# Rescheduling of the layer-norm rsqrt and apply steps across GpSimd and Vector in a hand-synchronised attention-style FFN plus MoE kernel

A Trainium2 kernel in raw Bass, reviewed for correctness before it was run.

## The reference

~~~python
import numpy as np
import jax
import jax.numpy as jnp
def _softmax(x, axis=-1):
    return jax.nn.softmax(x, axis=axis)
def _gelu(x):
    return jax.nn.gelu(x, approximate=True)
def _silu(x):
    return jax.nn.silu(x)
def _sigmoid(x):
    return jax.nn.sigmoid(x)
def _layernorm(x, axis=-1, eps=1e-05):
    m = jnp.mean(x, axis=axis, keepdims=True)
    v = jnp.var(x, axis=axis, keepdims=True)
    return (x - m) / jnp.sqrt(v + eps)
def _scatter_add(tgt, idx, src, axis=0):
    return tgt.at[idx].add(src)
def _segment_sum(src, seg, n):
    return jax.ops.segment_sum(src, seg, n)
kernel_name = 'mk_xattn_ffn_d1_seqx_r8_ead616'
def setup_inputs(seed: int=0):
    np.random.seed(seed)
    _w = jnp.asarray
    def _rec_inputs():
        import jax
        import jax.numpy as jnp
        _rk = jax.random.key(seed)
        x = -0.000125 + 0.9999 * jax.random.normal(jax.random.fold_in(_rk, 1), (4, 256, 256), jnp.float32)
        _lenS = 256 - jax.random.randint(jax.random.fold_in(_rk, 7), (4,), 0, max(1, 256 // 4) + 1, jnp.int32)
        _lenS2 = 256 - jax.random.randint(jax.random.fold_in(_rk, 8), (4,), 0, max(1, 256 // 4) + 1, jnp.int32)
        itok_BxS_13_99985 = jax.random.randint(jax.random.fold_in(_rk, 11), (4, 256), 13, 99986, jnp.int32)
        _ctx_2048P = jax.random.normal(jax.random.fold_in(_rk, 12), (4, 16, 256), jnp.float32)
        _ctx_2048c = jax.random.dirichlet(jax.random.fold_in(_rk, 512), 0.3 * jnp.ones((16,), jnp.float32), (4, 256))
        _ctx_2048t = jnp.einsum('bsk,bkd->bsd', _ctx_2048c, _ctx_2048P)
        _ctx_2048t = _ctx_2048t * jax.lax.rsqrt(jnp.mean(jnp.square(_ctx_2048t)) + 1e-12) * 0.953939
        ctx_2048 = 6.82029e-06 + 0.0200006 * (_ctx_2048t + 0.3 * jax.random.normal(jax.random.fold_in(_rk, 612), (4, 256, 256), jnp.float32))
        return (x, itok_BxS_13_99985, ctx_2048)
    x, itok_BxS_13_99985, ctx_2048 = _rec_inputs()
    def _L0_xattn_setup():
        import jax, jax.numpy as jnp
        import numpy as np
        B, S, D = (4, 512, 256)
        E = 4
        F = 1024 // E
        VOCAB = 12500
        key = jax.random.key(seed)
        k1, k2, k3, k4, k5 = jax.random.split(key, 5)
        hidden_states = jax.random.normal(k1, (B, S, D), dtype=jnp.float32)
        token_ids = jax.random.randint(k2, (B, S), 0, VOCAB, dtype=jnp.int64)
        Wg = jax.random.normal(k3, (E, F, D), dtype=jnp.float32) * 0.02
        Wu = jax.random.normal(k4, (E, F, D), dtype=jnp.float32) * 0.02
        Wd = jax.random.normal(k5, (E, D, F), dtype=jnp.float32) * 0.02
        return {'hidden_states': hidden_states, 'token_ids': token_ids, 'Wg': Wg, 'Wu': Wu, 'Wd': Wd}
    _L0_xattn_all = _L0_xattn_setup()
    _L0_xattn_in = {k: v for k, v in _L0_xattn_all.items() if k in ()}
    del _L0_xattn_all
    def _L0_ffn_setup():
        import jax, jax.numpy as jnp
        import numpy as np
        TOP_K = 2
        ROUTE_SCALE = 1.0
        key = jax.random.key(seed)
        ks = jax.random.split(key, 8)
        B, S, D = (4, 256, 256)
        E, I = (8, 176)
        SI = 2 * I
        s = lambda d: 1.0 / np.sqrt(d)
        return {'x': jax.random.normal(ks[0], (B, S, D), jnp.float32), 'gate_w': jax.random.normal(ks[1], (E, D), jnp.float32) * s(D), 'w1': jax.random.normal(ks[2], (E, I, D), jnp.float32) * s(D), 'w2': jax.random.normal(ks[3], (E, D, I), jnp.float32) * s(I), 'w3': jax.random.normal(ks[4], (E, I, D), jnp.float32) * s(D), 'sw1': jax.random.normal(ks[5], (SI, D), jnp.float32) * s(D), 'sw2': jax.random.normal(ks[6], (D, SI), jnp.float32) * s(SI), 'sw3': jax.random.normal(ks[7], (SI, D), jnp.float32) * s(D)}
    _L0_ffn_all = _L0_ffn_setup()
    _L0_ffn_in = {k: v for k, v in _L0_ffn_all.items() if k in ('gate_w', 'w1', 'w2', 'w3', 'sw1', 'sw2', 'sw3')}
    del _L0_ffn_all
    return {'x': x, 'itok_BxS_13_99985': itok_BxS_13_99985, 'ctx_2048': ctx_2048, 'L0_ffn_gate_w': _L0_ffn_in['gate_w'], 'L0_ffn_w1': _L0_ffn_in['w1'], 'L0_ffn_w2': _L0_ffn_in['w2'], 'L0_ffn_w3': _L0_ffn_in['w3'], 'L0_ffn_sw1': _L0_ffn_in['sw1'], 'L0_ffn_sw2': _L0_ffn_in['sw2'], 'L0_ffn_sw3': _L0_ffn_in['sw3']}
def reference(x, itok_BxS_13_99985, ctx_2048, L0_ffn_gate_w, L0_ffn_w1, L0_ffn_w2, L0_ffn_w3, L0_ffn_sw1, L0_ffn_sw2, L0_ffn_sw3):
    import jax
    import jax.numpy as jnp
    def _L0_xattn_ref(hidden_states, token_ids, Wg, Wu, Wd):
        import jax, jax.numpy as jnp
        import numpy as np
        B, S, D = (4, 512, 256)
        E = 4
        F = 1024 // E
        VOCAB = 12500
        tokens_per_expert = VOCAB // E
        tid = jnp.clip(token_ids, 0, VOCAB - 1)
        expert_ids = jnp.minimum(tid // tokens_per_expert, E - 1)
        out = jnp.zeros_like(hidden_states)
        for e in range(E):
            g = jax.nn.silu(jnp.einsum('bsd,fd->bsf', hidden_states, Wg[e]))
            u = jnp.einsum('bsd,fd->bsf', hidden_states, Wu[e])
            y = jnp.einsum('bsf,df->bsd', g * u, Wd[e])
            out = jnp.where((expert_ids == e)[..., None], y, out)
        return out
    def _L0_ffn_ref(x, gate_w, w1, w2, w3, sw1, sw2, sw3):
        import jax, jax.numpy as jnp
        import numpy as np
        TOP_K = 2
        ROUTE_SCALE = 1.0
        B, S, D = x.shape
        E = gate_w.shape[0]
        xt = x.reshape(-1, D)
        T = xt.shape[0]
        scores = jax.nn.softmax((xt @ gate_w.T).astype(jnp.float32), axis=-1)
        top_w, top_idx = jax.lax.top_k(scores, TOP_K)
        top_w = (top_w * ROUTE_SCALE).astype(x.dtype)
        dense_w = jnp.zeros((T, E), x.dtype).at[jnp.arange(T)[:, None], top_idx].add(top_w)
        y = jnp.zeros_like(xt)
        for e in range(E):
            h = jax.nn.silu(xt @ w1[e].T) * (xt @ w3[e].T)
            y = y + dense_w[:, e:e + 1] * (h @ w2[e].T)
        z = jax.nn.silu(xt @ sw1.T) * (xt @ sw3.T) @ sw2.T
        return (y + z).reshape(B, S, D)
    x = x + _L0_xattn_ref(_layernorm(x, axis=-1), itok_BxS_13_99985, ctx_2048, ctx_2048, ctx_2048)
    x = x + _L0_ffn_ref(_layernorm(x, axis=-1), L0_ffn_gate_w, L0_ffn_w1, L0_ffn_w2, L0_ffn_w3, L0_ffn_sw1, L0_ffn_sw2, L0_ffn_sw3)
    return x
_drawn_inputs = setup_inputs
def setup_inputs(seed=0):
    import zlib
    import numpy as np
    out = dict(_drawn_inputs(seed))
    spreads = {}
    factors = {}
    for name, (base, spread) in spreads.items():
        noise = np.random.default_rng([zlib.crc32(name.encode()), seed]).standard_normal(out[name].shape)
        drawn = base * np.exp(spread * noise) if base else spread * noise
        out[name] = jnp.asarray(drawn.astype(out[name].dtype))
    for name, factor in factors.items():
        out[name] = (out[name] * factor).astype(out[name].dtype)
    return out
~~~

## The kernel before

This version deadlocked:

~~~text
DeadlockException: Deadlock detected!
simulate(): machine quiescent with 29 timeline(s) still parked — deadlock:
  core 0 I-1386: parked on DeviceAcquire { device: Engine { engine: PE, component: WAIT_STAGE }, role: OTHER, parts: DeviceParts { mask: 65535, mode: 0 } }
  core 0 I-1386: parked on SemWait { wait: SyncWait { sync_type: semaphore, id: 144, ant_name: Some("hid_los"), wait_mode: sem_ge_imm, wait_value: Some(11), wait_reg: None }, receive_overhead_ns: 29 }
  core 0 I-1387: parked on DeviceAcquire { device: Engine { engine: PE, component: WAIT_STAGE }, role: OTHER, parts: DeviceParts { mask: 65535, mode: 0 } }
  core 0 I-1388: parked on DeviceAcquire { device: Engine { engine: PE, component: WAIT_STAGE }, role: OTHER, parts: DeviceParts { mask: 65535, mode: 0 } }
  core 0 I-1389: parked on DeviceAcquire { device: Engine { engine: PE, component: WAIT_STAGE }, role: OTHER, parts: DeviceParts { mask: 65535, mode: 0 } }
  core 0 I-1390: parked on DeviceAcquire { device: Engine { engine: PE, component: WAIT_STAGE }, role: OTHER, parts: DeviceParts { mask: 65535, mode: 0 } }
  core 0 I-1391: parked on DeviceAcquire { device: Engine { engine: PE, component: WAIT_STAGE }, role: OTHER, parts: DeviceParts { mask: 65535, mode: 0 } }
  core 0 I-1392: parked on DeviceAcquire { device: Engine { engine: PE, component: WAIT_STAGE }, role: OTHER, parts: DeviceParts { mask: 65535, mode: 0 } }
[cut]
~~~

~~~python
from contextlib import ExitStack
import concourse.bass as bass
from concourse import mybir
P = 128
T, D = 1024, 256
KD = D // P
HALVES = 2
TH = T // HALVES
TT = TH // P
EA = 4
FA = 256
IDS_PER_EXPERT = 12500 // EA
EB, IB = 8, 176
SHARED = 2 * IB
SHARED_TILES = -(-SHARED // P)
ROUTED_TILES = EB * IB // P
TILES_B = SHARED_TILES + ROUTED_TILES
WCOLS = 2 * KD * P + D
EPS = 1e-5
E_FLOAT = 2.718281828459045
TILES_A = EA * FA // P
STEPS_A = HALVES * TILES_A
STEPS_B = HALVES * TILES_B
STEPS = STEPS_A + STEPS_B
LAG_A = 2
RAW = 4
TOP = 2
B0 = STEPS_A
LN1B = dict(stats=0, apply=3, turn=5, copy=6)
LN2A = dict(stats=9, apply=11, turn=12, copy=13)
LN2B = dict(stats=B0 + 2, apply=B0 + 4, turn=B0 + 6, copy=B0 + 6)
ROUTE = [dict(gate=14, logits=14, weights=B0, turn=B0 + 1),
         dict(gate=B0 + 8, logits=B0 + 9, weights=B0 + 11, turn=B0 + 12)]
OUT_A = B0 + TILES_B + 1
W_LO_IN_A = 8
F32 = mybir.dt.float32
F32R = mybir.dt.float32r
I32 = mybir.dt.int32
U32 = mybir.dt.uint32
ALU = mybir.AluOpType
ACT = mybir.ActivationFunctionType
AX_X = mybir.AxisListType.X
def build(nc, x, tok, ctx_t, gate_t, w_b, consts, sel, out):
    x_tiles = x.rearrange("(t p) d -> p t d", p=P)
    out_tiles = out.rearrange("(t p) d -> p t d", p=P)
    with ExitStack() as ctx:
        def sb(name, shape, dt=F32):
            return ctx.enter_context(nc.sbuf_tensor(name, shape, dt))
        def bank(name):
            return ctx.enter_context(nc.psum_tensor(name, [P, 512], F32))
        def sem(name):
            return ctx.enter_context(nc.semaphore(name))
        xt = sb("xt", [P, HALVES * TT, D])
        ids = sb("ids", [P, T])
        cst = sb("cst", [P, P + TT * EB])
        ident = cst[:, 0:P]
        iota = cst[:, P:P + TT * EB].rearrange("p (t e) -> p t e", t=TT)
        sel_r = sb("sel_r", [P, ROUTED_TILES * P], F32R)
        c_raw = sb("c_raw", [P, EA, KD * D])
        c_hi = sb("c_hi", [P, EA, KD * D], F32R)
        c_lo = sb("c_lo", [P, EA, KD * D], F32R)
        w_raw = sb("w_raw", [P, RAW, WCOLS])
        w_hi = sb("w_hi", [P, TILES_B, WCOLS], F32R)
        w_lo = sb("w_lo", [P, TILES_B, WCOLS], F32R)
        sel_raw = w_raw[:, 0:2, :].rearrange("p a n -> p (a n)")[:, 0:ROUTED_TILES * P]
        g_raw = sb("g_raw", [P, KD, EB])
        g_hl = sb("g_hl", [P, KD, 2 * EB], F32R)
        stat = sb("stat", [P, TT, 6])
        mv = sb("mv", [P, TT, 2])
        var_eps = sb("var_eps", [P, TT])
        rstd = sb("rstd", [P, TT])
        power = sb("power", [P, TT])
        base_e = sb("base_e", [P, TT, EB])
        hn = sb("hn", [P, TT, D])
        ht_hi = [sb(f"ht_hi{s}", [P, KD, T], F32R) for s in range(2)]
        ht_lo = [sb(f"ht_lo{s}", [P, KD, T], F32R) for s in range(2)]
        tm = sb("tm", [P, 2, TH])
        sg = sb("sg", [P, 2, TH])
        hb = sb("hb", [P, 2, TH])
        ids_raw = hb[:, :, :].rearrange("p a n -> p (a n)").bitcast(I32)
        h_hi = [sb(f"h_hi{s}", [P, TH], F32R) for s in range(3)]
        h_lo = [sb(f"h_lo{s}", [P, TH], F32R) for s in range(3)]
        logit = sb("logit", [P, TT, EB])
        lmax = sb("lmax", [P, TT])
        lsub = sb("lsub", [P, TT, EB])
        lexp = sb("lexp", [P, TT, EB])
        lsum = sb("lsum", [P, TT])
        lrec = sb("lrec", [P, TT])
        score = sb("score", [P, TT, EB])
        top_w = sb("top_w", [P, TT, 8])
        top_i = sb("top_i", [P, TT, 8], U32)
        top_if = sb("top_if", [P, TT, TOP])
        hit = sb("hit", [P, TOP, TT, EB])
        part = sb("part", [P, TOP, TT, EB])
        dense = sb("dense", [P, TT, EB])
        dense_hl = sb("dense_hl", [P, TT, P])
        dense_r = sb("dense_r", [P, TT, EB], F32R)
        dense_t = [sb(f"dense_t{h}", [P, TH], F32R) for h in range(HALVES)]
        work = [bank(f"work{b}") for b in range(4)]
        acc = [bank(f"acc{b}") for b in range(4)]
        x_in = [sem(f"x_in{i}") for i in range(2 * HALVES)]
        ids_in, cst_in, sel_in, g_in = sem("ids_in"), sem("cst_in"), sem("sel_in"), sem("g_in")
        c_in = [sem(f"c_in{e}") for e in range(EA)]
        w_in = [sem(f"w_in{s}") for s in range(RAW)]
        out_done = sem("out_done")
        fills = sem("fills")
        resid = sem("resid")
        stats, moments, vars_ready = sem("stats"), sem("moments"), sem("vars_ready")
        rstds, normed = sem("rstds"), sem("normed")
        turned = sem("turned")
        ht_his, ht_los = sem("ht_his"), sem("ht_los")
        ids_step, ids_ready = sem("ids_step"), sem("ids_ready")
        c_his, c_los, w_his, w_los = sem("c_his"), sem("c_los"), sem("w_his"), sem("w_los")
        sel_ready, g_his, g_los = sem("sel_ready"), sem("g_his"), sem("g_los")
        up_a = sem("up_a")
        up_b = sem("up_b")
        spread = sem("spread")
        masked = sem("masked")
        weighted = sem("weighted")
        silus, hiddens = sem("silus"), sem("hiddens")
        hid_his, hid_los = sem("hid_his"), sem("hid_los")
        downs = sem("downs")
        gated = sem("gated")
        route = sem("route")
        shifted, exps = sem("shifted"), sem("exps")
        dense_ready, dense_turned, dense_copied = sem("dense_ready"), sem("dense_turned"), sem("dense_copied")
        first_pairs = sem("first_pairs")
        results = sem("results")
        block = ctx.enter_context(nc.Block())
        def half_a(n):
            return n // TILES_A
        def half_b(n):
            return (n - B0) // TILES_B
        def tile_b(n):
            return (n - B0) % TILES_B
        def routed(n):
            return n >= B0 and tile_b(n) >= SHARED_TILES
        def routed_before(n):
            return sum(routed(m) for m in range(B0, n))
        def f32(ap):
            return ap.bitcast(F32)
        @block.sync
        def _(sp):
            for i in range(2):
                sp.dma_start(xt[:, 2 * i:2 * i + 2, :], x_tiles[:, 2 * i:2 * i + 2, :]).then_inc(x_in[i], 16)
            sp.dma_start(c_raw[:, 0, :], ctx_t[0]).then_inc(c_in[0], 16)
            for i in range(2, 4):
                sp.dma_start(xt[:, 2 * i:2 * i + 2, :], x_tiles[:, 2 * i:2 * i + 2, :]).then_inc(x_in[i], 16)
            for e in range(1, EA):
                sp.dma_start(c_raw[:, e, :], ctx_t[e]).then_inc(c_in[e], 16)
            sp.dma_start(sel_raw, sel).then_inc(sel_in, 16)
            for g in range(TILES_B):
                if g == 0:
                    sp.wait_ge(sel_ready, 1)
                if g >= RAW:
                    sp.wait_ge(w_los, g - RAW + 1)
                sp.dma_start(w_raw[:, g % RAW, :], w_b[g]).then_inc(w_in[g % RAW], 16)
            for h in range(HALVES):
                for b in range(2):
                    sp.wait_ge(results, 2 * h + b + 1)
                    sp.dma_start(out_tiles[:, TT * h + 2 * b:TT * h + 2 * b + 2, :],
                                 xt[:, TT * h + 2 * b:TT * h + 2 * b + 2, :]).then_inc(out_done, 16)
            sp.wait_ge(out_done, 16 * 2 * HALVES)
        @block.gpsimd
        def _(pool):
            pool.memset(power[:, :], -0.5).then_inc(fills, 1)
            pool.memset(base_e[:, :, :], E_FLOAT).then_inc(fills, 1)
            pool.memset(dense_hl[:, :, :], 0.0).then_inc(fills, 1)
            pool.wait_ge(fills, 3)
            def rsqrt(n):
                pool.wait_ge(vars_ready, n + 1)
                if n >= 1:
                    pool.wait_ge(normed, TT * n)
                pool.tensor_tensor(rstd[:, :], var_eps[:, :], power[:, :], ALU.pow).then_inc(rstds, 1)
            def exponent(h):
                pool.wait_ge(shifted, h + 1)
                pool.tensor_tensor(lexp[:, :, :], base_e[:, :, :], lsub[:, :, :], ALU.pow).then_inc(exps, 1)
            def weights_lo(g):
                pool.wait_ge(w_his, g + 1)
                pool.tensor_tensor(w_lo[:, g, :], w_raw[:, g % RAW, :], f32(w_hi[:, g, :]),
                                   ALU.subtract).then_inc(w_los, 1)
            rsqrt(0)
            for e in range(EA):
                pool.wait_ge(c_his, e + 1)
                pool.tensor_tensor(c_lo[:, e, :], c_raw[:, e, :], f32(c_hi[:, e, :]),
                                   ALU.subtract).then_inc(c_los, 1)
            for n in range(STEPS_A):
                pool.wait_ge(hid_his, n + 1)
                if n >= 3:
                    pool.wait_ge(downs, n - 2)
                pool.tensor_tensor(h_lo[n % 3][:, :], hb[:, n % 2, :], f32(h_hi[n % 3][:, :]),
                                   ALU.subtract).then_inc(hid_los, 1)
                if n == LN1B["stats"] + 1:
                    rsqrt(1)
                if n == LN2A["stats"] + 1:
                    rsqrt(2)
                if n % 2 == 1 and n // 2 < W_LO_IN_A:
                    weights_lo(n // 2)
                if n == ROUTE[0]["logits"]:
                    exponent(0)
            rest = list(range(W_LO_IN_A, TILES_B))
            weights_lo(rest[0])
            weights_lo(rest[1])
            rsqrt(3)
            for g in rest[2:]:
                weights_lo(g)
            exponent(1)
        @block.scalar
        def _(act):
            act.dma_start(ids_raw, tok.partition_broadcast(P)).then_inc(ids_in, 16)
            act.dma_start(cst[:, :], consts).then_inc(cst_in, 16)
            act.dma_start(g_raw[:, :, :], gate_t).then_inc(g_in, 16)
            nc.scalar.preload_act_table(ACT.Silu)
            def ctx_hi(e):
                act.wait_ge(c_in[e], 16)
                act.activation(c_hi[:, e, :], c_raw[:, e, :], ACT.Copy).then_inc(c_his, 1)
            def turn_hi(n, k, src):
                s, h = n // 2, n % 2
                act.wait_ge(turned, KD * n + k + 1)
                act.activation(ht_hi[s][:, k, TH * h:TH * h + TH], src[:, :], ACT.Copy).then_inc(ht_his, 1)
            def dense_copy(h):
                act.wait_ge(dense_turned, h + 1)
                act.activation(dense_t[h][:, :], work[3][:, :], ACT.Copy).then_inc(dense_copied, 1)
            split_at = [2 * g for g in range(W_LO_IN_A)] + [B0 + g for g in range(TILES_B - W_LO_IN_A)]
            ctx_hi(0)
            for k in range(KD):
                turn_hi(0, k, work[2 + k])
            for e in range(1, EA):
                ctx_hi(e)
            act.wait_ge(sel_in, 16)
            act.activation(sel_r[:, :], sel_raw, ACT.Copy).then_inc(sel_ready, 1)
            for n in range(STEPS):
                if n < B0:
                    act.wait_ge(masked, n + 1)
                    src = tm[:, n % 2, :]
                else:
                    act.wait_ge(up_a, n + 1)
                    src = work[0][:, :]
                if n >= 2:
                    act.wait_ge(hiddens, n - 1)
                act.activation(sg[:, n % 2, :], src, ACT.Silu).then_inc(silus, 1)
                if n == LN1B["copy"]:
                    for k in range(KD):
                        turn_hi(1, k, work[2 + k])
                if n == LN2A["copy"]:
                    for k in range(KD):
                        turn_hi(2, k, work[2 + k])
                act.wait_ge(hiddens, n + 1)
                if n >= 3:
                    act.wait_ge(downs, n - 2)
                act.activation(h_hi[n % 3][:, :], hb[:, n % 2, :], ACT.Copy).then_inc(hid_his, 1)
                if n in split_at:
                    g = split_at.index(n)
                    act.wait_ge(w_in[g % RAW], 16 * (g // RAW + 1))
                    act.activation(w_hi[:, g, :], w_raw[:, g % RAW, :], ACT.Copy).then_inc(w_his, 1)
                for k in range(KD):
                    if n == LN2B["copy"] + k:
                        turn_hi(3, k, work[3])
                for h in range(HALVES):
                    if n == ROUTE[h]["turn"]:
                        dense_copy(h)
        @block.vector
        def _(dve):
            def norm_stats(n, b):
                h = n % 2
                if n < 2:
                    dve.wait_ge(x_in[2 * h + b], 16)
                else:
                    dve.wait_ge(downs, TILES_A * (h + 1))
                    rows = xt[:, TT * h + 2 * b:TT * h + 2 * b + 2, :].rearrange("p t d -> p (t d)")
                    dve.tensor_tensor(rows, acc[2 * h + b][:, :], rows, ALU.add).then_inc(resid, 1)
                    dve.wait_ge(resid, 2 * h + b + 1)
                for t in range(2 * b, 2 * b + 2):
                    dve.bn_stats(stat[:, t, :], xt[:, TT * h + t, :]).then_inc(stats, 1)
                for t in range(2 * b, 2 * b + 2):
                    dve.wait_ge(stats, TT * n + t + 1)
                    dve.bn_aggr(mv[:, t, :], stat[:, t, :]).then_inc(moments, 1)
                if b == 1:
                    dve.wait_ge(moments, TT * (n + 1))
                    dve.tensor_scalar(var_eps[:, :], mv[:, :, 1], EPS, None, ALU.add).then_inc(vars_ready, 1)
            def norm_apply(n, b):
                h = n % 2
                dve.wait_ge(rstds, n + 1)
                if n >= 1:
                    dve.wait_ge(turned, KD * n)
                for t in range(2 * b, 2 * b + 2):
                    dve.tensor_scalar(hn[:, t, :], xt[:, TT * h + t, :], mv[:, t, 0:1], rstd[:, t:t + 1],
                                      ALU.subtract, ALU.mult).then_inc(normed, 1)
            def turn_lo(n, k, src):
                s, h = n // 2, n % 2
                dve.wait_ge(ht_his, KD * n + k + 1)
                dve.tensor_tensor(ht_lo[s][:, k, TH * h:TH * h + TH], src[:, :],
                                  f32(ht_hi[s][:, k, TH * h:TH * h + TH]), ALU.subtract).then_inc(ht_los, 1)
            def expert_ids(h):
                cols = slice(TH * h, TH * h + TH)
                if h == 0:
                    dve.wait_ge(ids_in, 16)
                dve.tensor_scalar(ids[:, cols], ids_raw[:, cols], float(IDS_PER_EXPERT), None,
                                  ALU.is_ge).then_inc(ids_step, 1)
                for e in range(2, EA):
                    dve.wait_ge(ids_step, (EA - 1) * h + e - 1)
                    dve.scalar_tensor_tensor(out=ids[:, cols], in0=ids_raw[:, cols],
                                             scalar=float(e * IDS_PER_EXPERT), in1=ids[:, cols],
                                             op0=ALU.is_ge, op1=ALU.add).then_inc(ids_step, 1)
            LINKS = 15
            def link(h, i, ins):
                ins.then_inc(route, 1)
                dve.wait_ge(route, LINKS * h + i + 1)
            def bc(ap):
                return ap.unsqueeze(2).broadcast_to([P, TT, EB])
            def route_logits(h):
                dve.wait_ge(gated, h + 1)
                if h >= 1:
                    dve.wait_ge(exps, h)
                link(h, 0, dve.tensor_reduce(
                    logit[:, :, :], work[3][:, 0:TT * 2 * EB].rearrange("p (t s e) -> p t e s", t=TT, s=2),
                    AX_X, ALU.add))
                link(h, 1, dve.tensor_reduce(lmax[:, :], logit[:, :, :], AX_X, ALU.max))
                dve.tensor_tensor(lsub[:, :, :], logit[:, :, :], bc(lmax[:, :]),
                                  ALU.subtract).then_inc(shifted, 1)
            def route_weights(h):
                dve.wait_ge(exps, h + 1)
                link(h, 2, dve.tensor_reduce(lsum[:, :], lexp[:, :, :], AX_X, ALU.add))
                link(h, 3, dve.reciprocal(lrec[:, :], lsum[:, :]))
                link(h, 4, dve.tensor_tensor(score[:, :, :], lexp[:, :, :], bc(lrec[:, :]), ALU.mult))
                for t in range(TT):
                    ins = dve.max(top_w[:, t, :], score[:, t, :])
                link(h, 5, ins)
                for t in range(TT):
                    ins = dve.max_index(top_i[:, t, :], top_w[:, t, :], score[:, t, :])
                link(h, 6, ins)
                link(h, 7, dve.tensor_copy(top_if[:, :, :], top_i[:, :, 0:TOP]))
                for r in range(TOP):
                    ins = dve.tensor_tensor(hit[:, r, :, :], iota, bc(top_if[:, :, r]), ALU.is_equal)
                link(h, 8, ins)
                for r in range(TOP):
                    ins = dve.tensor_tensor(part[:, r, :, :], hit[:, r, :, :], bc(top_w[:, :, r]), ALU.mult)
                link(h, 9, ins)
                link(h, 10, dve.tensor_tensor(dense[:, :, :], part[:, 0, :, :], part[:, 1, :, :], ALU.add))
                link(h, 11, dve.tensor_copy(dense_r[:, :, :], dense[:, :, :]))
                if h == 0:
                    dve.wait_ge(fills, 3)
                else:
                    dve.wait_ge(dense_turned, h)
                dve.tensor_copy(dense_hl[:, :, 0:EB], f32(dense_r[:, :, :])).then_inc(dense_ready, 1)
                dve.tensor_tensor(dense_hl[:, :, EB:2 * EB], dense[:, :, :], f32(dense_r[:, :, :]),
                                  ALU.subtract).then_inc(dense_ready, 1)
                dve.wait_ge(dense_ready, 2 * (h + 1))
                dve.sem_inc(route, LINKS - 12)
            def hidden_lo(n):
                dve.wait_ge(hid_his, n + 1)
                if n >= 3:
                    dve.wait_ge(downs, n - 2)
                dve.tensor_tensor(h_lo[n % 3][:, :], hb[:, n % 2, :], f32(h_hi[n % 3][:, :]),
                                  ALU.subtract).then_inc(hid_los, 1)
            def output(h, b):
                if b == 0:
                    dve.wait_ge(first_pairs, h + 1)
                else:
                    dve.wait_ge(downs, B0 + TILES_B * (h + 1))
                rows = xt[:, TT * h + 2 * b:TT * h + 2 * b + 2, :].rearrange("p t d -> p (t d)")
                dve.tensor_tensor(rows, acc[2 * h + b][:, :], rows, ALU.add).then_inc(results, 1)
            def between(n):
                for m, at in ((1, LN1B), (2, LN2A), (3, LN2B)):
                    for b in range(2):
                        if n == at["stats"] + b:
                            norm_stats(m, b)
                        if n == at["apply"] + b - (m == 2):
                            norm_apply(m, b)
                    for k in range(KD):
                        if m < 3 and n == at["copy"]:
                            turn_lo(m, k, work[2 + k])
                        if m == 3 and n == at["copy"] + k:
                            turn_lo(m, k, work[3])
                if n == 2:
                    dve.wait_ge(g_in, 16)
                    dve.tensor_copy(g_hl[:, :, 0:EB], g_raw[:, :, :]).then_inc(g_his, 1)
                    dve.wait_ge(g_his, 1)
                    dve.tensor_tensor(g_hl[:, :, EB:2 * EB], g_raw[:, :, :], f32(g_hl[:, :, 0:EB]),
                                      ALU.subtract).then_inc(g_los, 1)
                for h in range(HALVES):
                    if n == ROUTE[h]["logits"]:
                        dve.wait_ge(cst_in, 16)
                        route_logits(h)
                    if n == ROUTE[h]["weights"]:
                        route_weights(h)
                for b in range(2):
                    if n == OUT_A + b:
                        output(0, b)
            for b in range(2):
                norm_stats(0, b)
            expert_ids(0)
            for b in range(2):
                norm_apply(0, b)
            expert_ids(1)
            for k in range(KD):
                turn_lo(0, k, work[2 + k])
            for n in range(STEPS):
                h_in = hb[:, n % 2, :]
                if n < B0:
                    h, e = half_a(n), n % TILES_A // (FA // P)
                    dve.wait_ge(up_a, n + 1)
                    if n == 0:
                        dve.wait_ge(ids_step, 2 * (EA - 1))
                    if n >= 2:
                        dve.wait_ge(silus, n - 1)
                        dve.wait_ge(hiddens, n - 1)
                    dve.scalar_tensor_tensor(out=tm[:, n % 2, :], in0=ids[:, TH * h:TH * h + TH],
                                             scalar=float(e), in1=work[n % 2][:, :], op0=ALU.is_equal,
                                             op1=ALU.mult).then_inc(masked, 1)
                    between(n)
                    dve.wait_ge(silus, n + 1)
                    if n >= 2:
                        dve.wait_ge(hid_los, n - 1)
                    dve.tensor_tensor(h_in, sg[:, n % 2, :], tm[:, n % 2, :], ALU.mult).then_inc(hiddens, 1)
                else:
                    if n > B0:
                        hidden_lo(n - 1)
                    gate = sg[:, n % 2, :]
                    dve.wait_ge(silus, n + 1)
                    if routed(n):
                        dve.wait_ge(spread, routed_before(n) + 1)
                        dve.tensor_tensor(tm[:, n % 2, :], work[2][:, :], gate, ALU.mult).then_inc(weighted, 1)
                        dve.wait_ge(weighted, routed_before(n) + 1)
                        gate = tm[:, n % 2, :]
                    dve.wait_ge(up_b, n - B0 + 1)
                    dve.wait_ge(hid_los, n - 1)
                    dve.tensor_tensor(h_in, work[1][:, :], gate, ALU.mult).then_inc(hiddens, 1)
                    between(n)
            hidden_lo(STEPS - 1)
            for b in range(2):
                output(1, b)
        @block.tensor
        def _(pe):
            def turn(n, k, dst):
                pe.wait_ge(normed, TT * (n + 1))
                if n >= 1:
                    pe.wait_ge(ht_los, KD * n - KD + k + 1)
                for t in range(TT):
                    mm = pe.transpose(dst[:, P * t:P * t + P], hn[:, t, P * k:P * k + P], ident)
                mm.then_inc(turned, 1)
            def up_passes(dst, hi, lo, s, h):
                cols = slice(TH * h, TH * h + TH)
                for k in range(KD):
                    for w, v in ((hi, ht_hi[s]), (hi, ht_lo[s]), (lo, ht_hi[s])):
                        mm = pe.matmul(dst[:, :], w(k), v[:, k, cols], start=(k == 0 and w is hi and v is ht_hi[s]),
                                       stop=(k == KD - 1 and w is lo))
                return mm
            def up(n):
                if n < B0:
                    h, e, f = half_a(n), n % TILES_A // (FA // P), n % (FA // P)
                    pe.wait_ge(c_los, e + 1)
                    pe.wait_ge(ht_los, KD * (h + 1))
                    if n >= 2:
                        pe.wait_ge(masked, n - 1)
                    up_passes(work[n % 2], lambda k: c_hi[:, e, D * k + P * f:D * k + P * f + P],
                              lambda k: c_lo[:, e, D * k + P * f:D * k + P * f + P], 0, h).then_inc(up_a, 1)
                    return
                h, g = half_b(n), tile_b(n)
                if routed(n):
                    r = routed_before(n)
                    if r == 0:
                        pe.wait_ge(sel_ready, 1)
                    pe.wait_ge(dense_copied, h + 1)
                    if r >= 1:
                        pe.wait_ge(weighted, r)
                    j = g - SHARED_TILES
                    pe.matmul(work[2][:, :], sel_r[:, P * j:P * j + P], dense_t[h][:, :],
                              start=True, stop=True).then_inc(spread, 1)
                pe.wait_ge(w_los, g + 1)
                pe.wait_ge(ht_los, KD * (2 + h + 1))
                if n == B0:
                    pe.wait_ge(masked, STEPS_A)
                else:
                    pe.wait_ge(silus, n)
                up_passes(work[0], lambda k: w_hi[:, g, P * k:P * k + P],
                          lambda k: w_lo[:, g, P * k:P * k + P], 1, h).then_inc(up_a, 1)
                if n > B0:
                    pe.wait_ge(hiddens, n)
                up_passes(work[1], lambda k: w_hi[:, g, P * (KD + k):P * (KD + k) + P],
                          lambda k: w_lo[:, g, P * (KD + k):P * (KD + k) + P], 1, h).then_inc(up_b, 1)
            def down(n):
                if n < B0:
                    h, first, last = half_a(n), n % TILES_A == 0, n % TILES_A == TILES_A - 1
                    e, f = n % TILES_A // (FA // P), n % (FA // P)
                    hi, lo = c_hi[:, e, D * f:D * f + D], c_lo[:, e, D * f:D * f + D]
                else:
                    h, g = half_b(n), tile_b(n)
                    first, last = g == 0, g == TILES_B - 1
                    hi, lo = w_hi[:, g, WCOLS - D:WCOLS], w_lo[:, g, WCOLS - D:WCOLS]
                    if first:
                        pe.wait_ge(resid, 2 * (h + 1))
                pe.wait_ge(hid_los, n + 1)
                for t in range(TT):
                    rows, cols = slice(P * t, P * t + P), slice(D * (t % 2), D * (t % 2) + D)
                    for i, (v, w) in enumerate(((h_hi, hi), (h_hi, lo), (h_lo, hi))):
                        mm = pe.matmul(acc[2 * h + t // 2][:, cols], v[n % 3][:, rows], w,
                                       start=(first and i == 0 and t % 2 == 0), stop=(last and i == 2),
                                       skip_group_check=True)
                    if n >= B0 and last and t == 1:
                        mm.then_inc(first_pairs, 1)
                mm.then_inc(downs, 1)
            def gate(h):
                pe.wait_ge(g_los, 1)
                pe.wait_ge(ht_los, KD * (2 + h + 1))
                for t in range(TT):
                    rows = slice(TH * h + P * t, TH * h + P * t + P)
                    for k in range(KD):
                        for v in (ht_hi[1], ht_lo[1]):
                            mm = pe.matmul(work[3][:, 2 * EB * t:2 * EB * t + 2 * EB], v[:, k, rows], g_hl[:, k, :],
                                           start=(k == 0 and v is ht_hi[1]), stop=(k == KD - 1 and v is ht_lo[1]))
                mm.then_inc(gated, 1)
            def dense_turn(h):
                pe.wait_ge(dense_ready, 2 * (h + 1))
                for t in range(TT):
                    mm = pe.transpose(work[3][:, P * t:P * t + P], dense_hl[:, t, :], ident)
                mm.then_inc(dense_turned, 1)
            pe.wait_ge(cst_in, 16)
            for k in range(KD):
                turn(0, k, work[2 + k])
            for n in range(STEPS):
                up(n)
                if n < B0:
                    if n >= LAG_A:
                        down(n - LAG_A)
                else:
                    if n == B0:
                        down(n - LAG_A)
                    down(n - 1)
                for m, at in ((1, LN1B), (2, LN2A)):
                    if n == at["turn"]:
                        for k in range(KD):
                            turn(m, k, work[2 + k])
                for k in range(KD):
                    if n == LN2B["turn"] + k:
                        if k == 0:
                            pe.wait_ge(dense_copied, 1)
                        else:
                            pe.wait_ge(ht_los, KD * 3 + k)
                        turn(3, k, work[3])
                for h in range(HALVES):
                    if n == ROUTE[h]["gate"]:
                        gate(h)
                    if n == ROUTE[h]["turn"]:
                        dense_turn(h)
            down(STEPS - 1)
def kernel(**inputs):
    import numpy as np
    import concourse.bacc as bacc
    from concourse.bass_utils import run_bass_kernel_spmd as run
    x = np.asarray(inputs["x"])
    tok = np.ascontiguousarray(np.asarray(inputs["itok_BxS_13_99985"]).reshape(T))
    c = np.asarray(inputs["ctx_2048"])
    ctx_t = np.ascontiguousarray(c.transpose(0, 2, 1).reshape(EA, KD, P, D).transpose(0, 2, 1, 3).reshape(EA, P, KD * D))
    def hidden_rows(shared, experts):
        s = np.zeros((SHARED_TILES * P, D), shared.dtype)
        s[:SHARED] = shared
        return np.concatenate([s, experts.reshape(EB * IB, D)]).reshape(TILES_B, P, D)
    def width_major(rows):
        return rows.transpose(0, 2, 1).reshape(TILES_B, KD, P, P).transpose(0, 2, 1, 3).reshape(TILES_B, P, KD * P)
    a = {k: np.asarray(inputs["L0_ffn_" + k]) for k in ("gate_w", "w1", "w2", "w3", "sw1", "sw2", "sw3")}
    w_b = np.ascontiguousarray(np.concatenate([
        width_major(hidden_rows(a["sw1"], a["w1"])), width_major(hidden_rows(a["sw3"], a["w3"])),
        hidden_rows(a["sw2"].T, a["w2"].transpose(0, 2, 1))], axis=2))
    gate_t = np.ascontiguousarray(a["gate_w"].T.reshape(KD, P, EB).transpose(1, 0, 2))
    consts = np.concatenate([np.eye(P, dtype=np.float32),
                             np.tile(np.arange(EB, dtype=np.float32), (P, TT))], axis=1)
    owner = np.arange(EB * IB) // IB
    sel = np.zeros((P, EB * IB), np.float32)
    sel[:2 * EB] = np.tile(owner == np.arange(EB)[:, None], (2, 1))
    nc = bacc.Bacc("TRN2", target_bir_lowering=False, num_devices=1)
    arrays, args = {}, []
    for name, v in (("x", np.ascontiguousarray(x.reshape(T, D))), ("tok", tok), ("ctx_t", ctx_t),
                    ("gate_t", gate_t), ("w_b", w_b), ("consts", consts), ("sel", sel)):
        arrays[name] = v
        args.append(nc.dram_tensor(name, v.shape, mybir.dt.from_np(v.dtype), kind="ExternalInput").ap())
    args.append(nc.dram_tensor("out", (T, D), F32, kind="ExternalOutput").ap())
    build(nc, *args)
    r = run(nc, [arrays], core_ids=[0])
    return r.results[0]["out"].reshape(x.shape)
~~~

## The change

The kernel runs two layer-normed residual blocks, a token-routed expert FFN (16 steps) and a shared-plus-top-2 MoE (28 steps), with raw semaphores and hi/lo float32r splits on every matmul. The change moves GpSimd's `rsqrt(1)` and `rsqrt(2)` one step earlier, to the step where their statistics begin. It also places both halves of the second block's first `norm_apply` at step 11. The Vector engine should then find `rstd` ready before it needs it, without holding up the hidden-state chain.

~~~diff
--- before.py
+++ after.py
@@ -189,11 +189,11 @@
                 if n >= 3:
                     pool.wait_ge(downs, n - 2)
                 pool.tensor_tensor(h_lo[n % 3][:, :], hb[:, n % 2, :], f32(h_hi[n % 3][:, :]),
                                    ALU.subtract).then_inc(hid_los, 1)
-                if n == LN1B["stats"] + 1:
+                if n == LN1B["stats"]:
                     rsqrt(1)
-                if n == LN2A["stats"] + 1:
+                if n == LN2A["stats"]:
                     rsqrt(2)
                 if n % 2 == 1 and n // 2 < W_LO_IN_A:
                     weights_lo(n // 2)
                 if n == ROUTE[0]["logits"]:
@@ -364,9 +364,9 @@
                 for m, at in ((1, LN1B), (2, LN2A), (3, LN2B)):
                     for b in range(2):
                         if n == at["stats"] + b:
                             norm_stats(m, b)
-                        if n == at["apply"] + b - (m == 2):
+                        if n == at["apply"] + (b if m != 2 else 0):
                             norm_apply(m, b)
                     for k in range(KD):
                         if m < 3 and n == at["copy"]:
                             turn_lo(m, k, work[2 + k])
~~~

## The check

The check is the build for the chip, then a run in the instruction-level simulator with its race detector on. The run must end, and the outputs must be finite and agree with the reference within bounds. The ways it can end:

A. it passes
B. a data race: two accesses to the same memory (SBUF, PSUM or DRAM) that nothing orders, a PSUM bank conflict among them
C. a semaphore race: a wait that different increments can meet, or an increment or clear that is not ordered with a wait and can change what the wait sees
D. deadlock or hang: instructions wait on each other for ever, whether the build finds the cycle, the simulator stops, or the run times out
E. NaN or inf turns up in an output or on the way
F. wrong values: finite, but they differ from the reference by more than the check allows
G. a read of memory that was never written or still holds another tile's data, or an access out of bounds
H. the build refuses the kernel: no space, an operand or instruction that the hardware rules do not allow, or a check of the builder such as low-precision accumulation
I. the chip stops the program with an error

## The review, before the run

Constants: `STEPS_A`=16, `TILES_B`=14, `B0`=16, `STEPS`=44.

**The old cycle.** Vector's `norm_apply(2, 0)` sat in `between(10)` and waited for `rstds`>=3. GpSimd produced that only after `h_lo(10)`, which needs `hiddens`=11, which Vector issues after `between(10)`. Now `rsqrt(2)` follows `h_lo(9)`. It needs `vars_ready`>=3 from `between(10)` and `normed`>=8 from steps 3 and 4. Vector finishes step 10 needing only `hid_los`>=9. `norm_apply(2, *)` at step 11 then gets `rstds`=3. The cycle is gone.

**`rsqrt(1)` at n=0.** It waits for `vars_ready`>=2 from `between(1)`. Vector step 1 needs `up_a`>=2 and no `hid_los`, so this is safe.

**`rstd`, `var_eps`, `hn`.** `rstd` is rewritten only after `normed`>=4n. `var_eps` is rewritten only after `rstds` has been waited on. `hn` is rewritten after `turned`>=2n. All safe.

**Later progress.**
- `turn(2)` at PE step 12 gets `normed`=12. `turn_lo(2)` at step 13 gives `ht_los`=6 for `gate(0)` at 14.
- `exponent(0)` follows `h_lo(14)` and is used at step 16.
- `rsqrt(3)` sits after `weights_lo(9)` and serves step 20.
- `w_raw` reload of tile g waits for `w_los`>=g-3. Tiles 12 and 13 need 9 and 10, both issued before `rsqrt(3)`.
- No new cycle found.

**PSUM.** All eight banks are used. `work[0/1]` are guarded by `masked`, then by `silus` and `hiddens`. `work[3]` passes through `ht_los`, `gated`, `dense_ready` and `dense_copied`. `acc` restarts after `resid`, and output reads wait on `first_pairs` or `downs`. One start per bank with disjoint column halves matches the written-bit rule. Safe.

**Layouts and numerics.** `ctx_t` serves both up and down. Masking before Silu gives zero for other experts. The three-pass split keeps fp32-like accuracy. Nothing suspicious.

**Least trusted place: the handover of `hid_los`.** For n<16 GpSimd increments it. From n=16 Vector does, in `hidden_lo(n - 1)`, called at the head of step n. Nothing orders GpSimd's 16th increment (`h_lo(15)`) before Vector's first (`hidden_lo(16)`).

Everything that precedes `hidden_lo(16)`, besides `silus`>=17, `up_b`>=1, `fills`>=3 and Vector's own `route` and `dense_ready` counts, which do not include `h_lo(15)` either:
- Vector step 16 waits `dve.wait_ge(hid_los, n - 1)`, which is 15 and covers only `h_lo(14)`.
- `dve.wait_ge(hid_his, n + 1)` is 17. ACT step 16 reaches it from `up_a`>=17, `hiddens`>=17 and `downs`>=14.
- `up(16)` comes before `down(14)` and `down(15)` in PE order. It waits `masked`>=16, `ht_los`>=6 and `w_los`>=1.
- `downs`>=14 means `down(13)`, which waited only for `hid_los`>=14.
- `route_weights(0)` waits `exps`>=1, which GpSimd issues before `h_lo(15)`.

None of these includes GpSimd's step 15. The value 16 can therefore be sixteen GpSimd increments, or fifteen plus one from Vector.

Two waits take 16 as proof that `h_lo(15)` is done:
- `down(15)` does `pe.wait_ge(hid_los, n + 1)` and then reads `h_lo[0]`.
- Vector step 17 waits for 16 before overwriting `hb[:, 1, :]`, which GpSimd reads for `h_lo(15)`. Vector's own increment just before can help meet that wait.

ACT's reuse of `h_hi[0]` at step 18 rests on `down(15)` and inherits the doubt.

In time GpSimd should win easily: one 512-column subtract against a Vector step that includes the whole `route_weights` chain. Values would probably be right, but a checker of ordering should object. The earlier run stalled around steps 10 to 12, so it never reached this place. Other semaphores have one producing engine, or, like `out_done`, are waited for at their full total.

Chances: A 20%, B 9%, C 62%, D 4%, E 0.5%, F 2%, G 1%, H 1%, I 0.5%.

Forecast: C.

## The result

The version failed with a semaphore race.

~~~text
SemaphoreRace: DVE (I-777) increments semaphore 144:hid_los from 16 to 17 and is not ordered after PE (I-1523)'s wait for it >= 16, which can be met by Pool (I-177) (incremented it to 16) and also by this update: on hardware the wait may pass after either.
~~~

## The repair

A later version passed the same check. Against the failing version:

~~~diff
--- before.py
+++ after.py
@@ -118,7 +118,8 @@
         masked = sem("masked")
         weighted = sem("weighted")
         silus, hiddens = sem("silus"), sem("hiddens")
-        hid_his, hid_los = sem("hid_his"), sem("hid_los")
+        hid_his = sem("hid_his")
+        hid_los_a, hid_los_b = sem("hid_los_a"), sem("hid_los_b")
         downs = sem("downs")
         gated = sem("gated")
         route = sem("route")
@@ -137,6 +138,11 @@
             return n >= B0 and tile_b(n) >= SHARED_TILES
         def routed_before(n):
             return sum(routed(m) for m in range(B0, n))
+        def hidden_split(eng, n):
+            if n < B0:
+                eng.wait_ge(hid_los_a, n + 1)
+            else:
+                eng.wait_ge(hid_los_b, n - B0 + 1)
         def f32(ap):
             return ap.bitcast(F32)
         @block.sync
@@ -189,7 +195,7 @@
                 if n >= 3:
                     pool.wait_ge(downs, n - 2)
                 pool.tensor_tensor(h_lo[n % 3][:, :], hb[:, n % 2, :], f32(h_hi[n % 3][:, :]),
-                                   ALU.subtract).then_inc(hid_los, 1)
+                                   ALU.subtract).then_inc(hid_los_a, 1)
                 if n == LN1B["stats"]:
                     rsqrt(1)
                 if n == LN2A["stats"]:
@@ -352,7 +358,7 @@
                 if n >= 3:
                     dve.wait_ge(downs, n - 2)
                 dve.tensor_tensor(h_lo[n % 3][:, :], hb[:, n % 2, :], f32(h_hi[n % 3][:, :]),
-                                  ALU.subtract).then_inc(hid_los, 1)
+                                  ALU.subtract).then_inc(hid_los_b, 1)
             def output(h, b):
                 if b == 0:
                     dve.wait_ge(first_pairs, h + 1)
@@ -411,7 +417,7 @@
                     between(n)
                     dve.wait_ge(silus, n + 1)
                     if n >= 2:
-                        dve.wait_ge(hid_los, n - 1)
+                        hidden_split(dve, n - 2)
                     dve.tensor_tensor(h_in, sg[:, n % 2, :], tm[:, n % 2, :], ALU.mult).then_inc(hiddens, 1)
                 else:
                     if n > B0:
@@ -424,7 +430,7 @@
                         dve.wait_ge(weighted, routed_before(n) + 1)
                         gate = tm[:, n % 2, :]
                     dve.wait_ge(up_b, n - B0 + 1)
-                    dve.wait_ge(hid_los, n - 1)
+                    hidden_split(dve, n - 2)
                     dve.tensor_tensor(h_in, work[1][:, :], gate, ALU.mult).then_inc(hiddens, 1)
                     between(n)
             hidden_lo(STEPS - 1)
@@ -490,7 +496,7 @@
                     hi, lo = w_hi[:, g, WCOLS - D:WCOLS], w_lo[:, g, WCOLS - D:WCOLS]
                     if first:
                         pe.wait_ge(resid, 2 * (h + 1))
-                pe.wait_ge(hid_los, n + 1)
+                hidden_split(pe, n)
                 for t in range(TT):
                     rows, cols = slice(P * t, P * t + P), slice(D * (t % 2), D * (t % 2) + D)
                     for i, (v, w) in enumerate(((h_hi, hi), (h_hi, lo), (h_lo, hi))):
~~~

## Why

**The fault.** In the failing version `hid_los` has two producers with no handover between them.
- For steps 0 to 15, GpSimd increments it after each `pool.tensor_tensor(h_lo[n % 3][:, :], ...)`.
- From step 16 on, Vector increments it in `hidden_lo(n)`, called as `hidden_lo(n - 1)` at the head of step n for n > `B0`.

PE uses one running count over both: `pe.wait_ge(hid_los, n + 1)` in `down(n)`.

**Counting out the message.** GpSimd increments once per step, so its update "to 16" is step 15. Vector's update "from 16 to 17" is its first, `hidden_lo(16)`. PE's wait for 16 is in `down(15)`.

Vector's first increment is not ordered after PE's wait:
- `hidden_lo(16)` waits for `hid_his` >= 17 and `downs` >= 14.
- `downs` = 14 is `down(13)`.
- In PE order, step 16 runs `up(16)`, then `down(14)`, then `down(15)`. The up passes that feed Scalar and Vector therefore come before `down(15)`.
- Vector's own step 16 waits only for `hid_los` >= 15, and `route_weights(0)` waits for `exps` >= 1, which is issued before GpSimd's step 15.

Nothing on this path includes GpSimd's step 15 either. If GpSimd is late, the count goes from 15 to 16 by Vector's update. `down(15)` then passes and reads `h_lo[0]`, which still holds the residue of step 12. In the simulated run GpSimd came first, and the checker objected because the other order is allowed.

**Relation to the change under review.** The diff touches none of these lines, and they were already in the version before it. That version stopped earlier: PE was parked on `hid_los` >= 11, which is `down(10)`. By the code, Vector at step 10 waited in `norm_apply(2, 0)` for `rstds` >= 3. GpSimd could issue that only after `h_lo(10)`, which needs Vector's `hiddens` from the end of step 10. In addition, the third `vars_ready` comes from `norm_stats(2, 1)`, later in the same `between(10)`. Removing the stall let the run reach the handover.

**The repair.** `hid_los` becomes `hid_los_a`, incremented only by GpSimd, and `hid_los_b`, incremented only by Vector. `hidden_split(eng, n)` chooses the semaphore and the count.
- `down(15)` now waits for `hid_los_a` >= 16, which only GpSimd's step 15 can supply.
- `down(16)` waits for `hid_los_b` >= 1.
- Vector's step 17 calls `hidden_split(dve, n - 2)`, so it too waits for `hid_los_a` >= 16 before it overwrites `hb[:, 1, :]`. Before, its own increment could help to meet that wait.

This is a cure and not a silencing: no wait on either semaphore can be met before the operation whose completion it stands for. All the lines of the repair belong to the split. The wait in the first-phase loop of Vector (n < 16) keeps its meaning and only follows the renaming.

**Not settled.** The message names PE's wait only; whether Vector's wait at step 17 would have been reported on its own is not shown. A cheaper repair, keeping one semaphore and making Vector wait for `hid_los` >= 16 before `hidden_lo(16)`, was not run. It would order the two producers, but whether the checker accepts it is open.

## On a chip

It could do harm: by the code, if GpSimd lagged at step 15, `down(15)` could multiply the stale correction term in `h_lo[0]` and Vector could overwrite `hb[:, 1, :]` under GpSimd's read, giving finite wrong values. The Trainium skill's "Trainium Architecture — The Big Picture" says that engines run independently and are ordered only through semaphores, so the bad order is permitted. No run on a chip is shown, and in the simulated run GpSimd's increment came first.

## The review in hindsight

The forecast was right, and the decisive step was the list headed "Everything that precedes `hidden_lo(16)`". It traced each wait back with numbers and found that none contains GpSimd's step 15. It then named `down(15)`'s wait for 16, which is the wait the checker reported.

The review stated the gap as GpSimd's sixteenth increment against Vector's first. The message states it as Vector's increment against PE's wait. The review's list covers both, since `downs` >= 14 stops at `down(13)` and `up(16)` comes before `down(15)`.

One omission lies away from the fault. Under "The old cycle" only the loop through `h_lo(10)` and `hiddens` is given. In `between(10)` the loop over `b` also placed `norm_apply(2, 0)` before `norm_stats(2, 1)`, which issues the third `vars_ready`. Moving `rsqrt(2)` alone would therefore have left Vector waiting on its own later instruction, and the second half of the diff was needed as well.

## What to carry to other kernels

Where one counting semaphore passes from one engine to another, list for every wait near the handover which increments can make up its value. If the new producer's first increment can come before the old producer's last, a count that either of them can meet no longer says which data is ready. One semaphore per producer, with a count per phase, passed the check here. When a change removes a deadlock, review the code behind the old stopping point as if it were new, because the run that deadlocked did not reach it.
